# Bias of one on the output-handshake semaphores `out_done` and `stored`, with every wait on them shifted to match

A Trainium2 kernel in raw Bass, reviewed for correctness before it was run.

## The reference

~~~python
import numpy as np
import jax
import jax.numpy as jnp
def _softmax(x, axis=-1):
    return jax.nn.softmax(x, axis=axis)
def _gelu(x):
    return jax.nn.gelu(x, approximate=True)
def _silu(x):
    return jax.nn.silu(x)
def _sigmoid(x):
    return jax.nn.sigmoid(x)
def _layernorm(x, axis=-1, eps=1e-05):
    m = jnp.mean(x, axis=axis, keepdims=True)
    v = jnp.var(x, axis=axis, keepdims=True)
    return (x - m) / jnp.sqrt(v + eps)
def _scatter_add(tgt, idx, src, axis=0):
    return tgt.at[idx].add(src)
def _segment_sum(src, seg, n):
    return jax.ops.segment_sum(src, seg, n)
kernel_name = 'mk_adj_preln_d2_adj_r2_1f0bf1'
def setup_inputs(seed: int=0):
    np.random.seed(seed)
    _w = jnp.asarray
    def _rec_inputs():
        import jax
        import jax.numpy as jnp
        _gk = jax.random.key(seed)
        x = -0.0002928 + 1 * jax.random.normal(jax.random.fold_in(_gk, 1), (8, 1024, 128), jnp.float32)
        _a = jax.random.bernoulli(jax.random.fold_in(_gk, 2), 0.00195312, (8, 1024, 1024))
        adj = _a.astype(jnp.int32)
        return (x, adj)
    x, adj = _rec_inputs()
    def _L0_gnn_setup():
        import jax, jax.numpy as jnp
        import numpy as np
        B, N, F_IN, F_OUT = (16, 512, 128, 128)
        ALPHA = 0.2
        NEG_BIG = -9000000000000000.0
        key = jax.random.key(seed)
        k1, k2, k3, k4 = jax.random.split(key, 4)
        h = jax.random.normal(k1, (B, N, F_IN), dtype=jnp.float32)
        adj = jax.random.randint(k2, (B, N, N), 0, 2, dtype=jnp.int32)
        def xavier(k, shape, gain=1.414):
            fan_in, fan_out = (shape[0], shape[1])
            bound = gain * np.sqrt(6.0 / (fan_in + fan_out))
            return jax.random.uniform(k, shape, dtype=jnp.float32, minval=-bound, maxval=bound)
        W = xavier(k3, (F_IN, F_OUT))
        a = xavier(k4, (2 * F_OUT, 1))
        return {'h': h, 'adj': adj, 'W': W, 'a': a}
    _L0_gnn_all = _L0_gnn_setup()
    _L0_gnn_in = {k: v for k, v in _L0_gnn_all.items() if k in ('W', 'a')}
    del _L0_gnn_all
    def _L1_gnn_setup():
        import jax, jax.numpy as jnp
        import numpy as np
        OUT = 128
        NUM_LAYERS = 3
        def _gru_cell(inp, h, w_ih, w_hh, b_ih, b_hh):
            gi = inp @ w_ih.T + b_ih
            gh = h @ w_hh.T + b_hh
            i_r, i_z, i_n = jnp.split(gi, 3, axis=-1)
            h_r, h_z, h_n = jnp.split(gh, 3, axis=-1)
            r = jax.nn.sigmoid(i_r + h_r)
            z = jax.nn.sigmoid(i_z + h_z)
            n = jnp.tanh(i_n + r * h_n)
            return (1.0 - z) * n + z * h
        key = jax.random.key(seed)
        ks = jax.random.split(key, 8)
        B, N, D = (32, 256, 128)
        x = jax.random.normal(ks[0], (B, N, D), dtype=jnp.float32)
        adj = jax.random.randint(ks[1], (B, N, N), 0, 2, dtype=jnp.int32)
        s = 1.0 / np.sqrt(OUT)
        weight = jax.random.uniform(ks[2], (NUM_LAYERS, OUT, OUT), jnp.float32, -s, s)
        w_ih = jax.random.uniform(ks[3], (3 * OUT, OUT), jnp.float32, -s, s)
        w_hh = jax.random.uniform(ks[4], (3 * OUT, OUT), jnp.float32, -s, s)
        b_ih = jax.random.uniform(ks[5], (3 * OUT,), jnp.float32, -s, s)
        b_hh = jax.random.uniform(ks[6], (3 * OUT,), jnp.float32, -s, s)
        return {'x': x, 'adj': adj, 'weight': weight, 'w_ih': w_ih, 'w_hh': w_hh, 'b_ih': b_ih, 'b_hh': b_hh}
    _L1_gnn_all = _L1_gnn_setup()
    _L1_gnn_in = {k: v for k, v in _L1_gnn_all.items() if k in ('weight', 'w_ih', 'w_hh', 'b_ih', 'b_hh')}
    del _L1_gnn_all
    return {'x': x, 'adj': adj, 'L0_gnn_W': _L0_gnn_in['W'], 'L0_gnn_a': _L0_gnn_in['a'], 'L1_gnn_weight': _L1_gnn_in['weight'], 'L1_gnn_w_ih': _L1_gnn_in['w_ih'], 'L1_gnn_w_hh': _L1_gnn_in['w_hh'], 'L1_gnn_b_ih': _L1_gnn_in['b_ih'], 'L1_gnn_b_hh': _L1_gnn_in['b_hh']}
def reference(x, adj, L0_gnn_W, L0_gnn_a, L1_gnn_weight, L1_gnn_w_ih, L1_gnn_w_hh, L1_gnn_b_ih, L1_gnn_b_hh):
    import jax
    import jax.numpy as jnp
    def _L0_gnn_ref(h, adj, W, a):
        import jax, jax.numpy as jnp
        import numpy as np
        B, N, F_IN, F_OUT = (16, 512, 128, 128)
        ALPHA = 0.2
        NEG_BIG = -9000000000000000.0
        Wh = jnp.matmul(h, W)
        a1 = a[:F_OUT, 0]
        a2 = a[F_OUT:, 0]
        e_i = jnp.einsum('bnf,f->bn', Wh, a1)
        e_j = jnp.einsum('bnf,f->bn', Wh, a2)
        e = e_i[:, :, None] + e_j[:, None, :]
        e = jnp.where(e > 0, e, ALPHA * e)
        e = jnp.where(adj > 0, e, NEG_BIG)
        attention = jax.nn.softmax(e, axis=2)
        h_prime = jnp.matmul(attention, Wh)
        return jax.nn.elu(h_prime)
    def _L1_gnn_ref(x, adj, weight, w_ih, w_hh, b_ih, b_hh):
        import jax, jax.numpy as jnp
        import numpy as np
        OUT = 128
        NUM_LAYERS = 3
        def _gru_cell(inp, h, w_ih, w_hh, b_ih, b_hh):
            gi = inp @ w_ih.T + b_ih
            gh = h @ w_hh.T + b_hh
            i_r, i_z, i_n = jnp.split(gi, 3, axis=-1)
            h_r, h_z, h_n = jnp.split(gh, 3, axis=-1)
            r = jax.nn.sigmoid(i_r + h_r)
            z = jax.nn.sigmoid(i_z + h_z)
            n = jnp.tanh(i_n + r * h_n)
            return (1.0 - z) * n + z * h
        A = (adj != 0).astype(x.dtype)
        h = x
        L = weight.shape[0]
        for i in range(L):
            m = jnp.einsum('bnd,de->bne', h, weight[i])
            aggr = jnp.einsum('bst,bsd->btd', A, m)
            h = _gru_cell(aggr, h, w_ih, w_hh, b_ih, b_hh)
        return h
    h = jnp.maximum(_layernorm(x, axis=-1), 0.0)
    x = x + _L0_gnn_ref(h, adj, L0_gnn_W, L0_gnn_a)
    h = jnp.maximum(_layernorm(x, axis=-1), 0.0)
    x = x + _L1_gnn_ref(h, adj, L1_gnn_weight, L1_gnn_w_ih, L1_gnn_w_hh, L1_gnn_b_ih, L1_gnn_b_hh)
    return x
_drawn_inputs = setup_inputs
def setup_inputs(seed=0):
    import zlib
    import numpy as np
    out = dict(_drawn_inputs(seed))
    spreads = {}
    factors = {'L1_gnn_b_hh': 3.17}
    for name, (base, spread) in spreads.items():
        noise = np.random.default_rng([zlib.crc32(name.encode()), seed]).standard_normal(out[name].shape)
        drawn = base * np.exp(spread * noise) if base else spread * noise
        out[name] = jnp.asarray(drawn.astype(out[name].dtype))
    for name, factor in factors.items():
        out[name] = (out[name] * factor).astype(out[name].dtype)
    return out
~~~

## The kernel before

This version passed the check below.

~~~python
from contextlib import ExitStack
import concourse.bass as bass
from concourse import mybir
F32 = mybir.dt.float32
F32R = mybir.dt.float32r
I32 = mybir.dt.int32
ALU = mybir.AluOpType
ACT = mybir.ActivationFunctionType
P = 128
SLOPE = 0.2
NEG_BIG = -9000000000000000.0
LN_EPS = 1e-5
FLT_BIG = 3.0e38
def gat_gru_kernel(nc, x, adj, gat_w, gat_a, layer_w, w_ih, w_hh, b_ih, b_hh, out):
    B, N, F = x.shape
    L = layer_w.shape[0]
    T = N // P
    HALF = N // 2
    TH = T // 2
    assert F == P and HALF == 512 and L == 3 and B % 2 == 0 and B >= 4
    QS = 2 * L
    QH = 2 * (L - 1)
    U = 3
    TA = 4
    x_v = x.rearrange("b (t p) f -> b p t f", p=P)
    adj_v = adj.rearrange("b (t p) n -> b t p n", p=P)
    out_v = out.rearrange("b (c t p) f -> b c p t f", p=P, c=2)
    with ExitStack() as ctx:
        def sb(name, shape, dt=F32):
            return ctx.enter_context(nc.sbuf_tensor(name, [P, *shape], dt))
        def bank(name):
            return ctx.enter_context(nc.psum_tensor(name, [P, HALF], F32))
        def sem(name):
            return ctx.enter_context(nc.semaphore(name))
        ident = sb("ident", [P])
        minus_half = sb("minus_half", [T])
        w0_in = sb("w0_in", [F])
        rows_in = ctx.enter_context(nc.sbuf_tensor("rows_in", [8, F], F32))
        vec = sb("vec", [8])
        a_in, bih_in, bhh_in = vec[:, 0:2], vec[:, 2:5], vec[:, 5:8]
        a_rep = sb("a_rep", [2 + P])
        whhT = sb("whhT", [3 * F])
        cT = sb("cT", [L, 3 * F])
        wa = sb("wa", [2 + P])
        b_sum = sb("b_sum", [3])
        b_rz = sb("b_rz", [3])
        b_hn = sb("b_hn", [3])
        x_nat = [sb(f"x_nat{i}", [T, F]) for i in range(2)]
        adj_in = [sb(f"adj_in{t}", [N], I32) for t in range(TA)]
        edges = [sb(f"edges{i}", [T, N], F32R) for i in range(2)]
        stats = sb("stats", [T, 6])
        mv = sb("mv", [T, 2])
        rstd = sb("rstd", [T])
        wh = sb("wh", [T, F])
        ej = sb("ej", [N])
        ei = sb("ei", [T, 2])
        neg = [sb(f"neg{i}", [N]) for i in range(2)]
        score = [sb(f"score{i}", [N]) for i in range(U)]
        nmax = sb("nmax", [T])
        rowsum = sb("rowsum", [T])
        rinv = sb("rinv", [T])
        score_setup = score[0]
        probT = sb("probT", [T, HALF])
        xn = probT[:, 0:2, :].rearrange("p a (t f) -> p (a t) f", f=F)
        hT = probT[:, 2:4, :].rearrange("p a n -> p (a n)")
        wl_in, wih_in, whh_in = probT[:, 4, 0:L * F], probT[:, 5, 0:3 * F], probT[:, 6, 0:3 * F]
        wT, wihT = score_setup[:, 0:(1 + L) * F], score_setup[:, (1 + L) * F:(4 + L) * F]
        aggT = sb("aggT", [HALF])
        att = sb("att", [TH, F])
        att_e = sb("att_e", [TH, F])
        x1 = [sb(f"x1_{i}", [T, F]) for i in range(2)]
        stats2 = sb("stats2", [TH, 6])
        mv2 = sb("mv2", [TH, 2])
        rstd2 = sb("rstd2", [TH])
        xn2 = sb("xn2", [TH, F])
        h0_hi = sb("h0_hi", [T, F], F32R)
        h0_lo = sb("h0_lo", [T, F], F32R)
        h0T = sb("h0T", [N])
        h_hi = sb("h_hi", [T, F], F32R)
        h_lo = sb("h_lo", [T, F], F32R)
        hkT = sb("hkT", [N])
        gT = [sb(f"gT{c}", [HALF]) for c in range(2)]
        hnb = [sb(f"hnb{c}", [HALF]) for c in range(2)]
        tr = [sb(f"tr{c}", [HALF]) for c in range(2)]
        tz = [sb(f"tz{c}", [HALF]) for c in range(2)]
        nn = [sb(f"nn{c}", [HALF]) for c in range(2)]
        pre = tr
        dd = [sb(f"dd{c}", [HALF]) for c in range(2)]
        out_sb = [nn[c][:].rearrange("p (t f) -> p t f", f=F) for c in range(2)]
        ps_g = [bank("ps_g0"), bank("ps_g1")]
        ps_hn, ps_r, ps_z, ps_in = bank("ps_hn"), bank("ps_r"), bank("ps_z"), bank("ps_in")
        ps_x = [bank("ps_x0"), bank("ps_x1")]
        ps_t = [ps_hn, ps_r]
        w_loaded, x_loaded = sem("w_loaded"), sem("x_loaded")
        adj_loaded = [sem(f"adj_loaded{t}") for t in range(TA)]
        stored = [sem(f"stored{c}") for c in range(2)]
        const_done, setup_pe, setup_dve = sem("const_done"), sem("setup_pe"), sem("setup_dve")
        stats_done, mv_done, vare_done = sem("stats_done"), sem("mv_done"), sem("vare_done")
        rstd_done, xn_done = sem("rstd_done"), sem("xn_done")
        xnT_ps, hT_done = sem("xnT_ps"), sem("hT_done")
        wh_ps, wh_done, ej_ps, ej_done = sem("wh_ps"), sem("wh_done"), sem("ej_ps"), sem("ej_done")
        ei_ps, ei_done = sem("ei_ps"), sem("ei_done")
        mask01_done, neg_done, edges_done = sem("mask01_done"), sem("neg_done"), sem("edges_done")
        sum_done, leaky_done, max_done = sem("sum_done"), sem("leaky_done"), sem("max_done")
        exp_done, probT_ps = sem("exp_done"), sem("probT_ps")
        probT_act, probT_dve = sem("probT_act"), sem("probT_dve")
        agg_ps, aggT_done, att_ps, rinv_done = sem("agg_ps"), sem("aggT_done"), sem("att_ps"), sem("rinv_done")
        att_done, attmin_done, atte_done = sem("att_done"), sem("attmin_done"), sem("atte_done")
        elu_done, x1_done = sem("elu_done"), sem("x1_done")
        stats2_done, mv2_done, vare2_done = sem("stats2_done"), sem("mv2_done"), sem("vare2_done")
        rstd2_done, xn2_done = sem("rstd2_done"), sem("xn2_done")
        h0_hi_done, h0_lo_done = sem("h0_hi_done"), sem("h0_lo_done")
        h0T_ps, h0T_done = sem("h0T_ps"), sem("h0T_done")
        g_ps, g_done = sem("g_ps"), sem("g_done")
        hn_ps, r_ps, z_ps, in_ps = sem("hn_ps"), sem("r_ps"), sem("z_ps"), sem("in_ps")
        hnb_done, tr_done, tz_done, n_done = sem("hnb_done"), sem("tr_done"), sem("tz_done"), sem("n_done")
        rh_done, pre_done, d_done = sem("rh_done"), sem("pre_done"), sem("d_done")
        zd_done, hk_done = sem("zd_done"), sem("hk_done")
        hk_ps, hi_done, lo_done, out_done = sem("hk_ps"), sem("hi_done"), sem("lo_done"), sem("out_done")
        JOBS = ([("xnT", c, hT_done, 2, c + 1) for c in range(2)]
                + [("wh", c, wh_done, 2, c + 1) for c in range(2)]
                + [("ej", c, ej_done, 2, c + 1) for c in range(2)]
                + [("ei", 0, ei_done, 1, 1)])
        def prob_jobs(t):
            return [("probT", 2 * t, probT_act, T, t + 1), ("probT", 2 * t + 1, probT_dve, T, t + 1)]
        for t in range(T):
            JOBS += prob_jobs(t)
            if t == TH - 1:
                JOBS += [("agg", 0, aggT_done, 2, 1)]
            if t == TH:
                JOBS += [("att", 0, att_done, 2, 1)]
            if t == T - 2:
                JOBS += [("h0T", 0, h0T_done, 2, 1)]
        JOBS += [("agg", 1, aggT_done, 2, 2), ("att", 1, att_done, 2, 2), ("h0T", 1, h0T_done, 2, 2)]
        JOB = {(kind, k): n for n, (kind, k, _, _, _) in enumerate(JOBS)}
        NJ = len(JOBS)
        assert NJ % 2 == 1
        def bank_of(kind, k, par):
            return ps_x[(JOB[kind, k] + par) % 2]
        def adj_count(b, t):
            return b * (16 * T // TA) + 16 * (t // TA + 1)
        def cols(c):
            return slice(c * HALF, (c + 1) * HALF)
        def tile_cols(t):
            return slice(t * P, (t + 1) * P)
        def wait_apart(eng, *waits):
            regs = count_regs[eng.engine]
            for reg, (_, n) in zip(regs, waits):
                eng.reg_mov(reg, n)
            eng.wait_ge(const_done, 2)
            for reg, (s, _) in zip(regs, waits):
                eng.wait_ge(s, reg)
        def run(eng, first, body):
            first()
            with eng.Fori(0, (B - 2) // 2) as i:
                body(i * 2, 0, True, True)
                body(i * 2 + 1, 1, True, True)
            body(B - 2, 0, True, False)
            body(B - 1, 1, False, False)
        count_regs = {e.engine: [e.alloc_register(f"{k}_count{i}") for i in range(2)]
                      for k, e in (("dve", nc.vector), ("pool", nc.gpsimd))}
        block = ctx.enter_context(nc.Block())
        @block.sync
        def _(sp):
            sp.dma_start(x_nat[0][:], x_v[0]).then_inc(x_loaded, 16)
            weights = [(w0_in[:], gat_w), (rows_in[0:2, :], gat_a.rearrange("(k p) o -> k (p o)", p=P)),
                       (wl_in.rearrange("p (l e) -> p l e", l=L), layer_w.rearrange("l d e -> d l e")),
                       (wih_in.rearrange("p (g f) -> p g f", g=3), w_ih.rearrange("(g p) f -> p g f", p=P)),
                       (whh_in.rearrange("p (g f) -> p g f", g=3), w_hh.rearrange("(g p) f -> p g f", p=P)),
                       (rows_in[2:5, :], b_ih.rearrange("(g p) -> g p", p=P)),
                       (rows_in[5:8, :], b_hh.rearrange("(g p) -> g p", p=P))]
            for dst, src in weights:
                sp.dma_start(dst, src).then_inc(w_loaded, 16)
            for t in range(TA):
                sp.dma_start(adj_in[t][:], adj_v[0, t]).then_inc(adj_loaded[t], 16)
            sp.wait_ge(x_loaded, 16)
            sp.dma_start(x_nat[1][:], x_v[1]).then_inc(x_loaded, 16)
            def load_adj(b, t):
                sp.wait_ge(edges_done, b * T + t - TA + 1)
                sp.wait_ge(mask01_done, b * T + t - TA + 1)
                sp.dma_start(adj_in[t % TA][:], adj_v[b, t]).then_inc(adj_loaded[t % TA], 16)
            for t in range(TA, T):
                load_adj(0, t)
            for t in range(TA):
                load_adj(1, t)
            def body(b, par, attend, prepare):
                if prepare:
                    sp.wait_ge(x1_done, b * 2 + 2)
                    sp.wait_ge(x_loaded, b * 16 + 32)
                    sp.dma_start(x_nat[par][:], x_v[b + 2]).then_inc(x_loaded, 16)
                if attend:
                    for t in range(TA, T):
                        load_adj(b + 1, t)
                if prepare:
                    for t in range(TA):
                        load_adj(b + 2, t)
                for c in range(2):
                    sp.wait_ge(out_done, b * 2 + c + 1)
                    sp.dma_start(out_v[b, c], out_sb[c]).then_inc(stored[c], 16)
            run(sp, lambda: None, body)
            for c in range(2):
                sp.wait_ge(stored[c], 16 * B)
        @block.gpsimd
        def _(pool):
            pool.memset(minus_half[:], -0.5)
            pool.memset(ident[:], 0.0).then_inc(const_done, 1)
            pool.wait_ge(const_done, 1)
            pool.affine_select(out=ident[:], in_=ident[:], compare_op=ALU.not_equal, fill=1.0, base=0,
                               pattern=[[-1, P]], channel_multiplier=1).then_inc(const_done, 1)
            pool.wait_ge(const_done, 2)
            def rstd_of(dst, var, k, got, n, added, done):
                wait_apart(pool, (got, n))
                pool.tensor_scalar(dst, var, LN_EPS, 1.0, ALU.add, ALU.mult).then_inc(added, 1)
                pool.wait_ge(added, n)
                pool.tensor_tensor(dst, dst, minus_half[:, 0:k], ALU.pow).then_inc(done, 1)
            def rstd1(b):
                rstd_of(rstd[:], mv[:, :, 1], T, mv_done, b + 1, vare_done, rstd_done)
            def rstd2_half(b, c):
                rstd_of(rstd2[:], mv2[:, :, 1], TH, mv2_done, b * 2 + c + 1, vare2_done, rstd2_done)
            def mask(b, t, first):
                waits = [(adj_loaded[t % TA], adj_count(b, t))]
                if not (first and t < 2):
                    waits += [(max_done, b * T + t - 1)]
                wait_apart(pool, *waits)
                pool.tensor_scalar(neg[t % 2][:], adj_in[t % TA][:], 1.0, 0.0, ALU.min, ALU.max).then_inc(mask01_done, 1)
                wait_apart(pool, (mask01_done, b * T + t + 1))
                pool.tensor_scalar(neg[t % 2][:], neg[t % 2][:], -1.0, -NEG_BIG, ALU.add,
                                   ALU.mult).then_inc(neg_done, 1)
            def h_minus_n(b, l, c):
                src = h0T if l == 0 else hkT
                pool.wait_ge(n_done, b * QS + 2 * l + c + 1)
                pool.tensor_tensor(dd[c][:], src[:, cols(c)], nn[c][:], ALU.subtract).then_inc(d_done, 1)
            def first():
                rstd1(0)
                for t in range(T):
                    mask(0, t, True)
                for c in range(2):
                    rstd2_half(0, c)
                rstd1(1)
            def body(b, par, attend, prepare):
                for l in range(L):
                    if attend:
                        mask(b + 1, 3 * l, False)
                        if 3 * l + 1 < T:
                            mask(b + 1, 3 * l + 1, False)
                        if l == L - 1:
                            rstd2_half(b + 1, 0)
                    h_minus_n(b, l, 0)
                    h_minus_n(b, l, 1)
                    if attend:
                        if 3 * l + 2 < T:
                            mask(b + 1, 3 * l + 2, False)
                if attend:
                    rstd2_half(b + 1, 1)
                if prepare:
                    rstd1(b + 2)
            run(pool, first, body)
        @block.scalar
        def _(act):
            def hT_half(b, par, c):
                act.wait_ge(xnT_ps, b * 2 + c + 1)
                act.activation(hT[:, cols(c)], bank_of("xnT", c, par)[:], ACT.Relu).then_inc(hT_done, 1)
            def ej_half(b, par, c):
                act.wait_ge(ej_ps, b * 2 + c + 1)
                act.activation(ej[:, cols(c)], bank_of("ej", c, par)[:], ACT.Copy).then_inc(ej_done, 1)
            def add_ei(b, t, first=False):
                act.wait_ge(ej_done, b * 2 + 2)
                act.wait_ge(ei_done, b + 1)
                if not (first and t < U):
                    act.wait_ge(probT_ps, (b * T + t - U + 1) * 2)
                act.activation(score[t % U][:], ej[:], ACT.Identity, bias=ei[:, t, 0:1]).then_inc(sum_done, 1)
            def exp_tile(b, t):
                act.wait_ge(max_done, b * T + t + 1)
                act.activation(score[t % U][:], score[t % U][:], ACT.Exp, bias=nmax[:, t:t + 1], scale=-1.0,
                               accum_out=rowsum[:, t:t + 1]).then_inc(exp_done, 1)
            def probT_tile(b, par, t):
                act.wait_ge(probT_ps, (b * T + t) * 2 + 1)
                act.activation(probT[:, 0:TH, tile_cols(t % TH)],
                               bank_of("probT", 2 * t, par)[:].rearrange("p (j i) -> p j i", j=TH),
                               ACT.Copy).then_inc(probT_act, 1)
            def aggT_half(b, par, c):
                act.wait_ge(agg_ps, b * 2 + c + 1)
                act.activation(aggT[:], bank_of("agg", c, par)[:], ACT.Copy).then_inc(aggT_done, 1)
            def elu_exp(b, c):
                act.wait_ge(attmin_done, b * 2 + c + 1)
                act.activation(att_e[:], att_e[:], ACT.Exp).then_inc(atte_done, 1)
            def h0T_half(b, par, c):
                act.wait_ge(h0T_ps, b * 2 + c + 1)
                act.activation(h0T[:, cols(c)], bank_of("h0T", c, par)[:], ACT.Relu).then_inc(h0T_done, 1)
            def g_half(b, l, c):
                act.wait_ge(g_ps, b * QS + 2 * l + c + 1)
                act.activation(gT[c][:], ps_g[c][:], ACT.Copy).then_inc(g_done, 1)
            def gates(b, l, c):
                n = b * QS + 2 * l + c + 1
                act.wait_ge(hn_ps, n)
                act.activation(hnb[c][:], ps_hn[:], ACT.Identity, bias=b_hn[:, 2:3], scale=0.5).then_inc(hnb_done, 1)
                act.wait_ge(r_ps, n)
                act.activation(tr[c][:], ps_r[:], ACT.Tanh, bias=b_rz[:, 0:1], scale=0.5).then_inc(tr_done, 1)
                act.wait_ge(z_ps, n)
                act.activation(tz[c][:], ps_z[:], ACT.Tanh, bias=b_rz[:, 1:2], scale=0.5).then_inc(tz_done, 1)
            def n_gate(b, l, c):
                if l == 0:
                    act.wait_ge(stored[c], b * 16)
                act.wait_ge(pre_done, b * QS + 2 * l + c + 1)
                act.activation(nn[c][:], pre[c][:], ACT.Tanh, bias=bih_in[:, 2:3]).then_inc(n_done, 1)
            def hi_half(b, l, c):
                act.wait_ge(hk_ps, b * QS + 2 * l + c + 1)
                act.activation(h_hi[:, c * TH:(c + 1) * TH, :], ps_t[c][:].rearrange("p (t f) -> p t f", t=TH),
                               ACT.Copy).then_inc(hi_done, 1)
            def position(b, par, t, first=False):
                if t + 1 < T:
                    add_ei(b, t + 1, first)
                if t >= 1:
                    probT_tile(b, par, t - 1)
                if t < T:
                    exp_tile(b, t)
                if t == TH:
                    aggT_half(b, par, 0)
                if t == TH + 1:
                    elu_exp(b, 0)
                if t == T - 1:
                    h0T_half(b, par, 0)
                if t == T:
                    aggT_half(b, par, 1)
                    elu_exp(b, 1)
                    h0T_half(b, par, 1)
            def prepare_batch(b, par, first=False):
                hT_half(b, par, 0)
                hT_half(b, par, 1)
                ej_half(b, par, 0)
                ej_half(b, par, 1)
                add_ei(b, 0, first)
            def first():
                act.wait_ge(setup_dve, 9)
                prepare_batch(0, 0, True)
                for t in range(T + 1):
                    position(0, 0, t, True)
                prepare_batch(1, 1)
            def body(b, par, attend, prepare):
                for l in range(L):
                    if attend:
                        position(b + 1, 1 - par, 3 * l)
                    if l > 0:
                        hi_half(b, l - 1, 1)
                    g_half(b, l, 0)
                    g_half(b, l, 1)
                    gates(b, l, 0)
                    if attend:
                        position(b + 1, 1 - par, 3 * l + 1)
                    n_gate(b, l, 0)
                    gates(b, l, 1)
                    n_gate(b, l, 1)
                    if attend and l < L - 1:
                        position(b + 1, 1 - par, 3 * l + 2)
                    if l < L - 1:
                        hi_half(b, l, 0)
                if attend:
                    position(b + 1, 1 - par, T)
                if prepare:
                    prepare_batch(b + 2, par)
            run(act, first, body)
        @block.vector
        def _(dve):
            def setup():
                dve.wait_ge(setup_pe, 1)
                dve.tensor_copy(vec[:], ps_in[:, 0:8]).then_inc(setup_dve, 1)
                dve.wait_ge(setup_dve, 1)
                dve.tensor_copy(a_rep[:, 0:2], a_in[:, 0:1].broadcast_to([P, 2])).then_inc(setup_dve, 1)
                dve.tensor_copy(a_rep[:, 2:2 + P], a_in[:, 1:2].broadcast_to([P, P])).then_inc(setup_dve, 1)
                dve.tensor_tensor(b_sum[:], bih_in, bhh_in, ALU.add).then_inc(setup_dve, 1)
                dve.tensor_scalar(b_hn[:], bhh_in, 0.5, None, ALU.mult).then_inc(setup_dve, 1)
                dve.wait_ge(setup_pe, 2)
                dve.tensor_copy(wT, ps_g[0][:]).then_inc(setup_dve, 1)
                dve.wait_ge(setup_pe, 3)
                dve.tensor_copy(wihT, ps_g[1][:, 0:3 * F]).then_inc(setup_dve, 1)
                dve.wait_ge(setup_pe, 4)
                dve.tensor_copy(whhT[:], ps_hn[:, 0:3 * F]).then_inc(setup_dve, 1)
                dve.wait_ge(setup_dve, 4)
                dve.tensor_scalar(b_rz[:], b_sum[:], 0.5, None, ALU.mult).then_inc(setup_dve, 1)
                for l, bk in enumerate((ps_r, ps_z, ps_in)):
                    dve.wait_ge(setup_pe, 5 + l)
                    dve.tensor_copy(cT[:, l, :], bk[:, 0:3 * F]).then_inc(setup_dve, 1)
                dve.wait_ge(setup_pe, 8)
                dve.tensor_copy(wa[:], ps_g[0][:, 0:2 + P]).then_inc(setup_dve, 1)
            def norm1(b, par):
                dve.wait_ge(x_loaded, b * 16 + 16)
                for t in range(T):
                    last = dve.bn_stats(stats[:, t, :], x_nat[par][:, t, :])
                last.then_inc(stats_done, 1)
                wait_apart(dve, (stats_done, b + 1))
                for t in range(T):
                    last = dve.bn_aggr(mv[:, t, :], stats[:, t, :])
                last.then_inc(mv_done, 1)
            def norm1_apply(b, par, first=False):
                dve.wait_ge(rstd_done, b + 1)
                if not first:
                    dve.wait_ge(agg_ps, b * 2)
                for t in range(T):
                    last = dve.tensor_scalar(xn[:, t, :], x_nat[par][:, t, :], mv[:, t, 0:1], rstd[:, t:t + 1],
                                             ALU.subtract, ALU.mult)
                last.then_inc(xn_done, 1)
            def wh_half(b, par, c):
                dve.wait_ge(wh_ps, b * 2 + c + 1)
                dve.tensor_copy(wh[:, c * TH:(c + 1) * TH, :],
                                bank_of("wh", c, par)[:].rearrange("p (t f) -> p t f", t=TH)).then_inc(wh_done, 1)
            def ei_copy(b, par):
                dve.wait_ge(ei_ps, b + 1)
                dve.tensor_copy(ei[:], bank_of("ei", 0, par)[:, 0:2 * T].rearrange("p (t k) -> p t k", k=2)
                                ).then_inc(ei_done, 1)
            def scores(b, par, t):
                u = score[t % U]
                dve.wait_ge(sum_done, b * T + t + 1)
                dve.scalar_tensor_tensor(u[:], u[:], SLOPE, u[:], ALU.mult, ALU.max).then_inc(leaky_done, 1)
                dve.wait_ge(adj_loaded[t % TA], adj_count(b, t))
                dve.tensor_scalar(edges[par][:, t, :], adj_in[t % TA][:], 0.0, None, ALU.not_equal).then_inc(edges_done, 1)
                wait_apart(dve, (leaky_done, b * T + t + 1), (neg_done, b * T + t + 1))
                dve.tensor_tensor_reduce(u[:], u[:], neg[t % 2][:], -1.0, FLT_BIG, ALU.add, ALU.min,
                                         nmax[:, t:t + 1]).then_inc(max_done, 1)
            def probT_tile(b, par, t):
                dve.wait_ge(probT_ps, (b * T + t) * 2 + 2)
                dve.tensor_copy(probT[:, TH:T, tile_cols(t % TH)],
                                bank_of("probT", 2 * t + 1, par)[:].rearrange("p (j i) -> p j i", j=TH)
                                ).then_inc(probT_dve, 1)
            def att_half(b, par, c):
                n = b * 2 + c + 1
                ts = slice(c * TH, (c + 1) * TH)
                dve.wait_ge(exp_done, b * T + (c + 1) * TH)
                dve.reciprocal(rinv[:, ts], rowsum[:, ts]).then_inc(rinv_done, 1)
                dve.wait_ge(rinv_done, n)
                dve.wait_ge(att_ps, n)
                for t in range(TH):
                    last = dve.tensor_scalar(att[:, t, :], bank_of("att", c, par)[:, tile_cols(t)],
                                             rinv[:, c * TH + t:c * TH + t + 1], None, ALU.mult)
                last.then_inc(att_done, 1)
                dve.wait_ge(att_done, n)
                dve.tensor_scalar(att_e[:], att[:], 0.0, None, ALU.min).then_inc(attmin_done, 1)
            def x1_half(b, par, c):
                n = b * 2 + c + 1
                ts = slice(c * TH, (c + 1) * TH)
                dve.wait_ge(atte_done, n)
                dve.scalar_tensor_tensor(att[:], att[:], 0.0, att_e[:], ALU.max, ALU.add).then_inc(elu_done, 1)
                dve.wait_ge(elu_done, n)
                dve.scalar_tensor_tensor(x1[par][:, ts, :], att[:], -1.0, x_nat[par][:, ts, :], ALU.add,
                                         ALU.add).then_inc(x1_done, 1)
                dve.wait_ge(x1_done, n)
                for t in range(TH):
                    last = dve.bn_stats(stats2[:, t, :], x1[par][:, c * TH + t, :])
                last.then_inc(stats2_done, 1)
                wait_apart(dve, (stats2_done, n))
                for t in range(TH):
                    last = dve.bn_aggr(mv2[:, t, :], stats2[:, t, :])
                last.then_inc(mv2_done, 1)
            def norm2_half(b, par, c):
                n = b * 2 + c + 1
                ts = slice(c * TH, (c + 1) * TH)
                dve.wait_ge(rstd2_done, n)
                if c == 1:
                    dve.wait_ge(h0T_ps, n - 1)
                for t in range(TH):
                    last = dve.tensor_scalar(xn2[:, t, :], x1[par][:, c * TH + t, :], mv2[:, t, 0:1],
                                             rstd2[:, t:t + 1], ALU.subtract, ALU.mult)
                last.then_inc(xn2_done, 1)
                dve.wait_ge(xn2_done, n)
                dve.tensor_scalar(h0_hi[:, ts, :], xn2[:], 0.0, None, ALU.max).then_inc(h0_hi_done, 1)
                dve.wait_ge(h0_hi_done, n)
                dve.scalar_tensor_tensor(h0_lo[:, ts, :], xn2[:], 0.0, h0_hi[:, ts, :], ALU.max,
                                         ALU.subtract).then_inc(h0_lo_done, 1)
            def n_input(b, l, c):
                n = b * QS + 2 * l + c + 1
                dve.wait_ge(tr_done, n)
                dve.scalar_tensor_tensor(pre[c][:], tr[c][:], 1.0, hnb[c][:], ALU.add, ALU.mult).then_inc(rh_done, 1)
                dve.wait_ge(rh_done, n)
                dve.wait_ge(in_ps, n)
                dve.tensor_tensor(pre[c][:], pre[c][:], ps_in[:], ALU.add).then_inc(pre_done, 1)
            def new_h(b, l, c):
                n = b * QS + 2 * l + c + 1
                dve.wait_ge(tz_done, n)
                dve.wait_ge(d_done, n)
                dve.scalar_tensor_tensor(dd[c][:], tz[c][:], 1.0, dd[c][:], ALU.add, ALU.mult).then_inc(zd_done, 1)
                dve.wait_ge(zd_done, n)
                dve.scalar_tensor_tensor(hkT[:, cols(c)], dd[c][:], 0.5, nn[c][:], ALU.mult,
                                         ALU.add).then_inc(hk_done, 1)
            def lo_half(b, l, c):
                ts = slice(c * TH, (c + 1) * TH)
                dve.wait_ge(hi_done, b * QH + 2 * l + c + 1)
                dve.tensor_tensor(h_lo[:, ts, :], ps_t[c][:].rearrange("p (t f) -> p t f", t=TH), h_hi[:, ts, :],
                                  ALU.subtract).then_inc(lo_done, 1)
            def out_half(b, par, c):
                dve.wait_ge(hk_ps, b * QS + 2 * (L - 1) + c + 1)
                dve.tensor_tensor(out_sb[c], ps_t[c][:].rearrange("p (t f) -> p t f", t=TH),
                                  x1[par][:, c * TH:(c + 1) * TH, :], ALU.add).then_inc(out_done, 1)
            def position(b, par, t):
                if t < T:
                    scores(b, par, t)
                if t >= 1:
                    probT_tile(b, par, t - 1)
                if t == TH + 1:
                    att_half(b, par, 0)
                if t == TH + 2:
                    x1_half(b, par, 0)
                if t == T - 1:
                    norm2_half(b, par, 0)
                if t == T:
                    att_half(b, par, 1)
                    x1_half(b, par, 1)
            def prepare_batch(b, par):
                wh_half(b, par, 0)
                wh_half(b, par, 1)
                ei_copy(b, par)
            def first():
                setup()
                norm1(0, 0)
                norm1_apply(0, 0, True)
                prepare_batch(0, 0)
                for t in range(T + 1):
                    position(0, 0, t)
                norm1(1, 1)
                norm2_half(0, 0, 1)
                norm1_apply(1, 1)
                prepare_batch(1, 1)
            def body(b, par, attend, prepare):
                for l in range(L):
                    if attend:
                        position(b + 1, 1 - par, 3 * l)
                    if l > 0:
                        lo_half(b, l - 1, 1)
                    n_input(b, l, 0)
                    if attend:
                        position(b + 1, 1 - par, 3 * l + 1)
                    new_h(b, l, 0)
                    n_input(b, l, 1)
                    new_h(b, l, 1)
                    if attend and l < L - 1:
                        position(b + 1, 1 - par, 3 * l + 2)
                    if l < L - 1:
                        lo_half(b, l, 0)
                out_half(b, par, 0)
                out_half(b, par, 1)
                if attend:
                    position(b + 1, 1 - par, T)
                if prepare:
                    norm1(b + 2, par)
                if attend:
                    norm2_half(b + 1, 1 - par, 1)
                if prepare:
                    norm1_apply(b + 2, par)
                    prepare_batch(b + 2, par)
            run(dve, first, body)
        @block.tensor
        def _(pe):
            def setup():
                pe.wait_ge(w_loaded, 16 * 7)
                pe.wait_ge(const_done, 2)
                pe.transpose(ps_in[:, 0:8], rows_in[:], ident[0:8, 0:8]).then_inc(setup_pe, 1)
                pe.transpose(ps_g[0][:, 0:P], w0_in[:], ident[:])
                for l in range(L):
                    last = pe.transpose(ps_g[0][:, tile_cols(1 + l)], wl_in[:, tile_cols(l)], ident[:])
                last.then_inc(setup_pe, 1)
                for src, bk in ((wih_in, ps_g[1]), (whh_in, ps_hn)):
                    for g in range(3):
                        last = pe.transpose(bk[:, tile_cols(g)], src[:, tile_cols(g)], ident[:])
                    last.then_inc(setup_pe, 1)
                pe.wait_ge(setup_dve, 7)
                for l, bk in enumerate((ps_r, ps_z, ps_in)):
                    pe.matmul(bk[:, 0:3 * F], wT[:, tile_cols(1 + l)], wihT, start=True, stop=True).then_inc(setup_pe, 1)
                pe.matmul(ps_g[0][:, 0:2 + P], wT[:, 0:F], a_rep[:], start=True, stop=True).then_inc(setup_pe, 1)
                pe.wait_ge(setup_dve, 13)
            def bank_free(kind, k, b, first=False):
                n = JOB[kind, k] - 2
                if n >= 0:
                    _, _, s, per, count = JOBS[n]
                    pe.wait_ge(s, b * per + count)
                elif not first:
                    _, _, s, per, count = JOBS[n + NJ]
                    pe.wait_ge(s, (b - 1) * per + count)
            def transposes(dst, src_tiles, done):
                for t, src in enumerate(src_tiles):
                    last = pe.transpose(dst[:, tile_cols(t)], src, ident[:])
                last.then_inc(done, 1)
            def prepare_batch(b, par, first=False):
                pe.wait_ge(xn_done, b + 1)
                for c in range(2):
                    bank_free("xnT", c, b, first)
                    transposes(bank_of("xnT", c, par), [xn[:, c * TH + t, :] for t in range(TH)], xnT_ps)
                for c in range(2):
                    bank_free("wh", c, b)
                    pe.wait_ge(hT_done, b * 2 + c + 1)
                    for t in range(TH):
                        last = pe.matmul(bank_of("wh", c, par)[:, tile_cols(t)], hT[:, tile_cols(c * TH + t)],
                                         w0_in[:], start=True, stop=True)
                    last.then_inc(wh_ps, 1)
                for c in range(2):
                    bank_free("ej", c, b)
                    pe.matmul(bank_of("ej", c, par)[:], wa[:, 2:2 + P], hT[:, cols(c)], start=True,
                              stop=True).then_inc(ej_ps, 1)
                bank_free("ei", 0, b)
                for t in range(T):
                    last = pe.matmul(bank_of("ei", 0, par)[:, 2 * t:2 * t + 2], hT[:, tile_cols(t)], wa[:, 0:2],
                                     start=True, stop=True)
                last.then_inc(ei_ps, 1)
            def probT_tile(b, par, t):
                pe.wait_ge(exp_done, b * T + t + 1)
                for k in range(2):
                    bank_free("probT", 2 * t + k, b)
                    transposes(bank_of("probT", 2 * t + k, par),
                               [score[t % U][:, tile_cols(k * TH + j)] for j in range(TH)], probT_ps)
            def agg_half(b, par, c):
                bank_free("agg", c, b)
                pe.wait_ge(probT_act, b * T + (c + 1) * TH)
                pe.wait_ge(probT_dve, b * T + (c + 1) * TH)
                for j in range(T):
                    last = pe.matmul(bank_of("agg", c, par)[:], wh[:, j, :], probT[:, j, :], start=(j == 0),
                                     stop=(j == T - 1))
                last.then_inc(agg_ps, 1)
            def att_half(b, par, c):
                bank_free("att", c, b)
                pe.wait_ge(aggT_done, b * 2 + c + 1)
                transposes(bank_of("att", c, par), [aggT[:, tile_cols(t)] for t in range(TH)], att_ps)
            def h0T_half(b, par, c):
                bank_free("h0T", c, b)
                pe.wait_ge(xn2_done, b * 2 + c + 1)
                transposes(bank_of("h0T", c, par), [xn2[:, t, :] for t in range(TH)], h0T_ps)
            def position(b, par, t):
                if t >= 1:
                    probT_tile(b, par, t - 1)
                if t == TH:
                    agg_half(b, par, 0)
                if t == TH + 1:
                    att_half(b, par, 0)
                if t == T - 1:
                    h0T_half(b, par, 0)
                if t == T:
                    agg_half(b, par, 1)
                    att_half(b, par, 1)
            def neighbours(b, par, l, k):
                if l == 0:
                    hi, lo = h0_hi, h0_lo
                    pe.wait_ge(h0_lo_done, b * 2 + k + 1)
                else:
                    hi, lo = h_hi, h_lo
                    pe.wait_ge(lo_done, b * QH + 2 * (l - 1) + k + 1)
                for c in range(2):
                    for s in range(k * TH, (k + 1) * TH):
                        for part in (hi, lo):
                            last = pe.matmul(ps_g[c][:], part[:, s, :], edges[par][:, s, cols(c)],
                                             start=(s == 0 and part is hi), stop=(s == T - 1 and part is lo))
                    if k == 1:
                        last.then_inc(g_ps, 1)
            def gates(b, l, c):
                n = b * QS + 2 * l + c + 1
                h = (h0T if l == 0 else hkT)[:, cols(c)]
                if l == 0:
                    pe.wait_ge(h0T_done, b * 2 + c + 1)
                    if c == 0:
                        pe.wait_ge(out_done, b * 2)
                if c == 1:
                    pe.wait_ge(hnb_done, n - 1)
                pe.matmul(ps_hn[:], whhT[:, 2 * F:3 * F], h, start=True, stop=True).then_inc(hn_ps, 1)
                for g, (bk, free, done) in enumerate(((ps_r, tr_done, r_ps), (ps_z, tz_done, z_ps))):
                    if c == 1:
                        pe.wait_ge(free, n - 1)
                    pe.matmul(bk[:], whhT[:, g * F:(g + 1) * F], h, start=True, stop=False)
                    if g == 0:
                        pe.wait_ge(g_done, n)
                    pe.matmul(bk[:], cT[:, l, g * F:(g + 1) * F], gT[c][:], start=False, stop=True).then_inc(done, 1)
                if c == 1:
                    pe.wait_ge(pre_done, n - 1)
                pe.matmul(ps_in[:], cT[:, l, 2 * F:3 * F], gT[c][:], start=True, stop=True).then_inc(in_ps, 1)
            def h_back(b, l, c):
                n = b * QS + 2 * l + c + 1
                pe.wait_ge(hk_done, n)
                if c == 0:
                    pe.wait_ge(hnb_done, n + 1)
                transposes(ps_t[c], [hkT[:, tile_cols(c * TH + t)] for t in range(TH)], hk_ps)
            def first():
                setup()
                prepare_batch(0, 0, True)
                for t in range(T + 1):
                    position(0, 0, t)
                h0T_half(0, 0, 1)
                prepare_batch(1, 1)
            def body(b, par, attend, prepare):
                for l in range(L):
                    neighbours(b, par, l, 0)
                    if attend:
                        position(b + 1, 1 - par, 3 * l)
                    if l > 0:
                        h_back(b, l - 1, 1)
                    neighbours(b, par, l, 1)
                    gates(b, l, 0)
                    if attend:
                        position(b + 1, 1 - par, 3 * l + 1)
                    gates(b, l, 1)
                    if attend and l < L - 1:
                        position(b + 1, 1 - par, 3 * l + 2)
                    h_back(b, l, 0)
                h_back(b, L - 1, 1)
                if attend:
                    position(b + 1, 1 - par, T)
                    h0T_half(b + 1, 1 - par, 1)
                if prepare:
                    prepare_batch(b + 2, par)
            run(pe, first, body)
_INS = ["x", "adj", "L0_gnn_W", "L0_gnn_a", "L1_gnn_weight", "L1_gnn_w_ih", "L1_gnn_w_hh", "L1_gnn_b_ih",
        "L1_gnn_b_hh"]
def kernel(**inputs):
    import numpy as _np
    import concourse.bacc as _bacc
    from concourse import mybir as _mybir
    from concourse.bass_utils import run_bass_kernel_spmd as _run
    nc = _bacc.Bacc("TRN2", target_bir_lowering=False, num_devices=1)
    arrays, args = {}, []
    for name in _INS:
        a = _np.ascontiguousarray(inputs[name])
        arrays[f"in_{name}"] = a
        args.append(nc.dram_tensor(f"in_{name}", a.shape, _mybir.dt.from_np(a.dtype), kind="ExternalInput").ap())
    shape = arrays["in_x"].shape
    args.append(nc.dram_tensor("out_0", shape, _mybir.dt.float32, kind="ExternalOutput").ap())
    gat_gru_kernel(nc, *args)
    r = _run(nc, [arrays], core_ids=[0])
    return r.results[0]["out_0"]
~~~

## The change

The change starts the output counters `out_done`, `stored[0]` and `stored[1]` at one rather than zero. The Vector engine adds the one to each during setup, and every wait on these semaphores is raised by the same amount. No wait in the batch loop then has a threshold of zero, so the first batch passes through the same kind of real wait as the later ones. The computation, the buffers and the order of the stores are unchanged.

~~~diff
--- before.py
+++ after.py
@@ -194,13 +194,13 @@
                 if prepare:
                     for t in range(TA):
                         load_adj(b + 2, t)
                 for c in range(2):
-                    sp.wait_ge(out_done, b * 2 + c + 1)
+                    sp.wait_ge(out_done, b * 2 + c + 2)
                     sp.dma_start(out_v[b, c], out_sb[c]).then_inc(stored[c], 16)
             run(sp, lambda: None, body)
             for c in range(2):
-                sp.wait_ge(stored[c], 16 * B)
+                sp.wait_ge(stored[c], 16 * B + 1)
         @block.gpsimd
         def _(pool):
             pool.memset(minus_half[:], -0.5)
             pool.memset(ident[:], 0.0).then_inc(const_done, 1)
@@ -299,9 +299,9 @@
                 act.wait_ge(z_ps, n)
                 act.activation(tz[c][:], ps_z[:], ACT.Tanh, bias=b_rz[:, 1:2], scale=0.5).then_inc(tz_done, 1)
             def n_gate(b, l, c):
                 if l == 0:
-                    act.wait_ge(stored[c], b * 16)
+                    act.wait_ge(stored[c], b * 16 + 1)
                 act.wait_ge(pre_done, b * QS + 2 * l + c + 1)
                 act.activation(nn[c][:], pre[c][:], ACT.Tanh, bias=bih_in[:, 2:3]).then_inc(n_done, 1)
             def hi_half(b, l, c):
                 act.wait_ge(hk_ps, b * QS + 2 * l + c + 1)
@@ -363,8 +363,11 @@
         def _(dve):
             def setup():
                 dve.wait_ge(setup_pe, 1)
                 dve.tensor_copy(vec[:], ps_in[:, 0:8]).then_inc(setup_dve, 1)
+                dve.sem_inc(out_done, 1)
+                dve.sem_inc(stored[0], 1)
+                dve.sem_inc(stored[1], 1)
                 dve.wait_ge(setup_dve, 1)
                 dve.tensor_copy(a_rep[:, 0:2], a_in[:, 0:1].broadcast_to([P, 2])).then_inc(setup_dve, 1)
                 dve.tensor_copy(a_rep[:, 2:2 + P], a_in[:, 1:2].broadcast_to([P, P])).then_inc(setup_dve, 1)
                 dve.tensor_tensor(b_sum[:], bih_in, bhh_in, ALU.add).then_inc(setup_dve, 1)
@@ -651,9 +654,9 @@
                 h = (h0T if l == 0 else hkT)[:, cols(c)]
                 if l == 0:
                     pe.wait_ge(h0T_done, b * 2 + c + 1)
                     if c == 0:
-                        pe.wait_ge(out_done, b * 2)
+                        pe.wait_ge(out_done, b * 2 + 1)
                 if c == 1:
                     pe.wait_ge(hnb_done, n - 1)
                 pe.matmul(ps_hn[:], whhT[:, 2 * F:3 * F], h, start=True, stop=True).then_inc(hn_ps, 1)
                 for g, (bk, free, done) in enumerate(((ps_r, tr_done, r_ps), (ps_z, tz_done, z_ps))):
~~~

## The check

The check is the build for the chip, then a run in the instruction-level simulator with its race detector on. The run must end, and the outputs must be finite and agree with the reference within bounds. The ways it can end:

A. it passes
B. a data race: two accesses to the same memory (SBUF, PSUM or DRAM) that nothing orders, a PSUM bank conflict among them
C. a semaphore race: a wait that different increments can meet, or an increment or clear that is not ordered with a wait and can change what the wait sees
D. deadlock or hang: instructions wait on each other for ever, whether the build finds the cycle, the simulator stops, or the run times out
E. NaN or inf turns up in an output or on the way
F. wrong values: finite, but they differ from the reference by more than the check allows
G. a read of memory that was never written or still holds another tile's data, or an access out of bounds
H. the build refuses the kernel: no space, an operand or instruction that the hardware rules do not allow, or a check of the builder such as low-precision accumulation
I. the chip stops the program with an error

## The review, before the run

The diff touches only three semaphores. No operand, shape, bank or instruction with data is altered, so numerics, layouts and uninitialised reads stay as in the version that passed.

**`out_done`, counts.** DVE adds 1 in `setup()`, then `out_half` adds 1 per half.
- After `out_half(b, c)` the value is 1 + 2b + c + 1 = 2b + c + 2. SP waits for exactly that: `sp.wait_ge(out_done, b * 2 + c + 2)`.
- The last SP wait (b=7, c=1) is 17, and the total is 1 + 16 = 17.
- PE waits `b * 2 + 1` before it reuses `ps_hn` and `ps_r`, which `out_half(b-1)` reads through `ps_t`. After batch b-1 the value is 2b + 1. For b=0 only the bias can meet it, because `out_half(0, 0)` depends on the gates behind that wait.
- There are no other waits on `out_done`; both sites were shifted.

**`stored[c]`, counts.** DVE adds 1, and each batch's store adds 16.
- After b stores the value is 16b + 1, which `act.wait_ge(stored[c], b * 16 + 1)` asks for before `n_gate` rewrites `nn[c]`, the storage behind `out_sb[c]`.
- If the bias were missing from the sum, 15 engines of store b plus others could confuse the count. The bias always lands first, so 16b + 1 still means every increment of b whole stores.
- The final `16 * B + 1` is 129, and the total is 1 + 8·16 = 129.

**Mixed sources on `stored[c]`.** This is the place that deserves the least trust: a DVE increment and DMA increments now share a semaphore.
- The Trainium skill's page "DMA: Bandwidth & Descriptors" advises a dedicated DMA semaphore that is zero at first use, with waits at multiples of 16. The change departs from that advice. A builder or simulator that enforces it would refuse the kernel.
- By ordering it is sound. `dve.sem_inc(stored[0], 1)` precedes every `out_half` in DVE program order. SP issues a store only after `out_done` shows that `out_half`.
- ACT's wait at batch b precedes `n_done`, then the `hk` chain, then `out_done`, then store b. Store b therefore cannot meet ACT's wait for batch b.
- Store b+1 cannot be in flight with store b on one semaphore. ACT waits for store b before it writes `nn[c]` for batch b+1.

**Ordering of the sequencer increments.** `sem_inc` may fire before the preceding `tensor_copy` completes. Nobody uses these three semaphores as evidence of that copy; `setup_dve` carries that, and its counts (1, 4, 7, 9, 13) are untouched.

**Deadlock.** The increments follow `dve.wait_ge(setup_pe, 1)`, which the first PE transpose meets after weights and constants. PE's setup never waits on `out_done` or `stored`. The first consumers of the bias are the layer-0 gates in `body`, long after `first()` has run setup. DVE does not wait on the three semaphores, so no new cycle appears.

**Loop trips.** `Fori` runs three trips and covers b=0..5; b=6 and b=7 follow unrolled. The thresholds are linear in `b`, and the added constant does not change how they are lowered. The setup increment lies outside the loop, so it happens once.

**Buffers still in flight.** `nn[c]` against the store, `ps_t` against `out_half`, and `x1[par]` keep the same protection, each threshold and count having moved together by one.

**Remaining doubt.** `sem_inc` as a standalone DVE instruction is new in this file. A builder check on DMA semaphores, or a detector that objects to two kinds of producer, would be the way to fail. Causality closes the second; no line in the file closes the first.

Chances: A 73%, B 2%, C 10%, D 3%, E 0.5%, F 1%, G 0.5%, H 8%, I 2%.

Forecast: A.

## The result

The version passed the check.

## Which parts matter

Each of these was run through the same check:

- the change without its part at lines 198 to 198 (from `sp.wait_ge(out_done, b * 2 + c + 1)`) of the kernel before: failed with a data race ("RaceCondition: Single-core race (core 0) / WRITE(nn0) without proper synchronization with prior op READ(nn0) that updates stored0 to 17, but this WRITE only waited on stored0 >= 1. The prior op is SDMA packets on HWDGE queue of SP (qSPDynamicHW) engines 0,1,2,3,4,5,6,7,8,9,10,11,12,13,14,15 (#30 on engine 0). / Prior Instruction I-199 :  SP DMACopy out=[dt.float32@out_0_set:R[SP_tmp_197][[128, 128], [16384, 4], [1, 128]], R64[SP_bcreg1_lo:SP_bcreg1_hi]] in=[dt.float32@nn0_set:[[512, 128], [128, 4], [1, 128]], R64[SP_bcreg1_lo:SP_bcreg1_hi]] queue=qSPDyna")
- the change without its part at lines 202 to 202 (from `sp.wait_ge(stored[c], 16 * B)`) of the kernel before: failed with a semaphore race ("SemaphoreRace: SP (I-332) waits for semaphore $106 stored0 >= 128, which can be met part-way through SP (I-328) (incremented it to 129): on hardware the wait may pass before all of it has landed.")
- the change without its part at lines 367 to 367 (from `dve.wait_ge(setup_dve, 1)`) of the kernel before: deadlocked ("DeadlockException: Deadlock detected! / simulate(): machine quiescent with 18 timeline(s) still parked — deadlock: /   core 0 I-1023: parked on SemWait { wait: SyncWait { sync_type: semaphore, id: 154, ant_name: Some("hn_ps"), wait_mode: sem_ge_reg, wait_value: None, wait_reg: Some("Activation_tmp_1014") }, receive_overhead_ns: 8 }")

## Why

The change holds because every producer total and every wait on the three semaphores moves by the same one. The bias is also ordered before any increment it could be mixed up with. Three left-out-part runs show how tight this is.

**The store's wait on `out_done`.** `sp.wait_ge(out_done, b * 2 + c + 2)` is met exactly by the bias plus the 2b + c + 1 completions of `out_half` up to this half. With the old threshold and the bias kept, batch 0, half 0 asks for 1, which `dve.sem_inc(out_done, 1)` supplies during setup. The store then reads `nn0` before that half is finished. That run failed with a data race: the store "updates stored0 to 17" (1 + 16), while the write of `nn0` "only waited on stored0 >= 1". That threshold is the one `act.wait_ge(stored[c], b * 16 + 1)` gives at b = 0. None of the later writes of `nn0` in batch 0 has a further wait on `stored[0]`, and those by `n_gate` for layer 2 and by `out_half` rely on the SP threshold to hold store 0 back until `out_half(0, 0)` is done.

**The final wait on `stored[c]`.** The total is 1 + 8·16 = 129, and the kernel waits for `16 * B + 1` = 129. With 128 left in place, seven stores and the bias give 113, and fifteen of the last store's sixteen increments reach 128. The simulator reported a semaphore race: the wait "can be met part-way through" the DMA that brings it to 129. The Trainium skill's page "DMA: Bandwidth & Descriptors" states the rule behind this: only the full increment shows that all data has landed.

**The setup increments.** Without them PE stops first in code order. In the first loop trip, layer 0, c = 0, `pe.wait_ge(out_done, b * 2 + 1)` asks for 1 before the first matmul that increments `hn_ps`. The only other source of `out_done` is `out_half`, which needs `hk_ps` from `h_back` of the last layer, later in PE's own order. ACT's first wait on `hn_ps` is therefore never met. The run deadlocked, and the printed text shows ACT parked on `hn_ps`. PE's own parked wait is not in that text and is inferred from the code.

**Two kinds of producer on `stored[c]`.** The bias increments precede every `out_half` in DVE order, and SP issues a store only after `out_done` shows that `out_half`. So the bias comes before store 0. ACT's batch-b wait precedes `n_done`, `hk_done`, `hk_ps` and `out_done`, so store b cannot help to meet it. The build and the race detector accepted this.

**Not settled.** Two parts were not left out in any run.
- ACT's wait at its old `b * 16` would be 16 at b = 1, which the bias plus fifteen increments meet. A semaphore race like the second one is expected, but this was not run.
- PE's wait at its old `b * 2` would be met for b ≥ 1 once `out_half(b - 1, 0)` is done, one half early for `ps_r`. PE also waits on `h0_lo_done` for `norm2_half` of half 1, which DVE issues after both `out_half` calls. That may order the read anyway. Whether this part is needed for the check is not run.

## On a chip

The pass does not show how a chip behaves when `dve.sem_inc` and SP's DMA completions share `stored[c]`. The skill page "DMA: Bandwidth & Descriptors" asks for a dedicated DMA semaphore that is 0 at first use and waits at multiples of 16, and this version follows neither. By the code's ordering every wait still requires the full sixteen of each earlier store, but nothing shown is a run on a chip.

## The review in hindsight

The forecast was right. What decided it was counting each threshold against its total (17 for `out_done`, 129 for `stored[c]`) and then showing that the bias precedes every store through `out_half` and `out_done`. The second and third runs confirm the final count and the need for the setup increments.

One step was muddled: "If the bias were missing from the sum, 15 engines of store b plus others could confuse the count." The hazard lies the other way. With the bias present and a wait left at a multiple of 16, the bias and fifteen engines meet the wait, as 113 + 15 = 128 can in the second run. With the bias missing, the waits would starve; the third run's deadlock agrees with that for `out_done`.

The review did not mention that PE's wait may have a second ordering through `h0_lo_done`.

## What to carry to other kernels

When a semaphore gets a starting offset, list every wait on it and work out its threshold against the running total, including the final wait outside the loop. A wait left too low by one on a DMA semaphore can be met by fifteen of sixteen increments, and one on a handshake can release its consumer one step early. Then check that the offset is added by an instruction that does not depend on the waits it must satisfy, and that it is ordered before the first ordinary increment. On a semaphore that DMAs increment, an offset departs from the rule that it be 0 at first use, and this pass does not show that doing so is safe on a chip.
